# A change to a kernel

A Trainium2 kernel in raw Bass. Each change is traced through the code before it is run; then its result is given, and at the end why.

## The inputs

The reference program's inputs, by name, type and shape:

~~~text
x: float32 [3125, 256]
src: int32 [53125]
dst: int32 [53125]
edge_attr_10: float32 [53125, 10]
edge_attr_4: float32 [53125, 4]
edge_attr_64: float32 [53125, 64]
L0_gnn_W1l: float32 [512, 256]
L0_gnn_b1: float32 [512]
L0_gnn_W1r: float32 [512, 256]
L0_gnn_W2l: float32 [256, 512]
L0_gnn_b2: float32 [256]
L0_gnn_W2r: float32 [256, 512]
L1_gnn_W1: float32 [256, 576]
L1_gnn_b1: float32 [256]
L1_gnn_W2: float32 [256, 256]
L1_gnn_b2: float32 [256]
L1_gnn_W_ih: float32 [768, 256]
L1_gnn_b_ih: float32 [768]
L1_gnn_W_hh: float32 [768, 256]
L1_gnn_b_hh: float32 [768]
L2_gnn_eps: float32 [1]
L2_gnn_W1: float32 [256, 512]
L2_gnn_b1: float32 [512]
L2_gnn_W2: float32 [512, 256]
L2_gnn_b2: float32 [256]
L2_gnn_gamma: float32 [256]
L2_gnn_beta: float32 [256]
L3_gnn_w_00_0: float32 [64, 64]
L3_gnn_w_11_0: float32 [64, 64]
L3_gnn_w_01_1: float32 [64, 64]
L3_gnn_w_10_1: float32 [64, 64]
L3_gnn_fc_w1: float32 [10, 64]
L3_gnn_fc_w2: float32 [64, 1]
~~~

## The kernel

This version passes the check below. Parts that the changes do not touch are left out, as marked.

~~~python
from contextlib import ExitStack
import concourse.bass as bass
from concourse import mybir
F32 = mybir.dt.float32
I32 = mybir.dt.int32
ALU = mybir.AluOpType
ACT = mybir.ActivationFunctionType
AX = mybir.AxisListType
ds = bass.ds
P = 128
N_NODES = 3125
N_EDGES = 53125
D = 256
# ... lines 14 to 16 left out
RAD = 10
NT = -(-N_NODES // P)
NP = NT * P
LAST = N_NODES - (NT - 1) * P
GT = 8
RING = 2 * GT
TURNS = -(-N_EDGES // (P * RING))
ET = TURNS * RING
# ... lines 25 to 27 left out
ROWS = NP + P
# ... lines 29 to 31 left out
NB = 5
NTURNS = NT // NB
TMP = RING * SLOT // NB
GRP = GT * P
EQS = 4
MATRICES = 2 * EQS
# ... lines 38 to 44 stand in the diff
COEF = ALPHA * SILU_NORM / 8.0 / 4.0
PLAIN, GRU, ANG = range(3)
def gnn_program(nc, t_in, out):
    ctx = ExitStack()
    with ctx:
# ... lines 50 to 67 left out
        ident = sb("ident", [P, P])
# ... lines 69 to 80 left out
        rel = sb("rel", [P, ET])
# ... lines 82 to 101 left out
        hT = sb("hT", [P, 2 * NP])
# ... lines 103 to 118 left out
        qwin = sb("qwin", [P, 2, D])
# ... lines 120 to 128 left out
        inv_deg = sb("inv_deg", [P, NT])
        st = sb("st", [P, NB, 6])
        mv = sb("mv", [P, NB, 2])
        std = sb("std", [P, NB])
        rstd = sb("rstd", [P, NB])
        eps = sb("eps", [P, 1])
# ... lines 135 to 141 stand in the diff
        w1c = sb("w1c", [ED, D])
        fc1 = sb("fc1", [2 * RAD, 2 * MUL])
        fc2 = sb("fc2", [2 * MUL, 2])
        silu = z[:, :, :].rearrange("p a b -> p (a b)")[:, 0:GRP]
# ... lines 146 to 151 stand in the diff
            return ring[:, s * SLOT + a:s * SLOT + b]
        def tmp(j, a, b):
            return ring[:, j * TMP + a:j * TMP + b]
# ... lines 155 to 160 left out
        s_local = sem("s_local")
# ... lines 162 to 183 left out
        s_eq_act = sem("s_eq_act")
# ... lines 185 to 219 left out
        s_w = sem("s_w")
        s_wx = sem("s_wx")
        s_lnst, s_lnmv, s_lnrs, s_lnc = (sem(f"s_ln{q}") for q in ("st", "mv", "rs", "c"))
        s_sd = sem("s_sd")
        s_h = sem("s_h")
        s_tr = sem("s_tr")
        s_trc = sem("s_trc")
        s_tr2 = sem("s_tr2")
        s_trc2 = sem("s_trc2")
        s_m1, s_m2, s_m3 = (sem(f"s_m{q}") for q in (1, 2, 3))
        s_a1, s_a2, s_a3 = (sem(f"s_a{q}") for q in (1, 2, 3))
        s_v = [sem(f"s_v{q}") for q in range(8)]
        s_st = [sem(f"s_st{j}") for j in range(NB)]
# ... lines 233 to 235 left out
        s_bn = sem("s_bn")
# ... lines 237 to 239 left out
        def done(q, i, j):
            return NB + NT * q + NB * i + j + 1
        def freed(q, i, j):
            return NT * q + NB * i + j + 1
# ... lines 244 to 247 left out
        def node(i, j, width):
            return ds((NB * i + j) * width, width)
        def hT_at(i, j):
            return hT[:, :].rearrange("p (c n) -> p c n", c=2)[:, :, node(i, j, P)]
# ... lines 252 to 254 left out
        def pair(ap):
            return ap.rearrange("p (c n) -> p c n", c=2)
        def waited(eng):
            eng.sem_inc(s_waited[eng.engine], 1)
        NODE_TURNS = (0, NTURNS)
# ... lines 260 to 264 left out
        def stored(turns):
            return 16 + 16 * turns
# ... lines 267 to 272 left out
        def _(sp):
# ... lines 274 to 419 left out
            def gru_loads():
                for h in range(2):
                    gru_half(0, h)
                with sp.Fori(1, TURNS) as i:
                    for h in range(2):
                        sp.wait_ge(s_geq, RING * i - RING + GT * (h + 1))
                        waited(sp)
# ... lines 427 to 431 left out
                    sp.dma_start(table_gh[ds(i * P - P, P), :], gh_now).then_inc(s_ghst, 16)
# ... lines 433 to 440 left out
            sp.wait_ge(s_ghst, 16 * (NT + 1))
            def load_sums(i):
# ... lines 443 to 461 stand in the diff
            sp.wait_ge(s_m3, done(0, NTURNS - 1, NB - 1))
            sp.dma_start(wt[:, 0:1024], t_in["L2_w1"]).then_inc(s_w, 16)
            sp.dma_start(wt[:, 1024:2048], t_in["L2_w2"]).then_inc(s_w, 16)
# ... lines 465 to 471 stand in the diff
            with sp.Fori(*NODE_TURNS) as i:
                for j in range(NB):
                    sp.wait_ge(s_tr, freed(4, i, j))
                    sp.dma_start(tmp(j, 1280, 1536), table3[node(i, j, P), :]).then_inc(s_hin[j], 16)
            sp.wait_ge(s_a2, done(3, NTURNS - 1, NB - 1))
            sp.dma_start(wt[:, 0:1024], t_in["L3_w"]).then_inc(s_w, 16)
            with sp.Fori(*NODE_TURNS) as i:
                for j in range(NB):
                    sp.wait_ge(s_a2, done(4, i, j))
                    sp.dma_start(table4[node(i, j, P), :], tmp(j, 512, 1024)).then_inc(s_st[j], 16)
# ... lines 482 to 488 left out
            sp.dma_start(out[(NT - 1) * P:N_NODES, :], x[0:LAST, (NT - 1) * D:NT * D]).then_inc(s_end, 16)
            sp.wait_ge(s_end, 16 * (NTURNS + 1))
        @block.gpsimd
        def _(pool):
# ... lines 493 to 583 left out
            with pool.Fori(*NODE_TURNS) as i:
                for c in range(1, CHAINS):
                    for j in range(NB):
# ... lines 587 to 590 left out
                        waited(pool)
                        pool.dma_start(sums_at(j), sums_src[c][node(i, j, P), :],
                                       accum_op=ALU.add).then_inc(s_sums_add[j], 16)
            for j in range(NB):
                pool.wait_ge(s_st[j], stored(NTURNS * 4))
            dst_pass(3)
            for j in range(NB):
                pool.wait_ge(s_st[j], stored(NTURNS * 5))
            dst_pass(4)
        @block.scalar
        def _(act):
            for s in (s_h, s_a1, s_a2, s_a3, s_trc2):
# ... lines 603 to 606 left out
                act.sem_inc(s, 2)
# ... lines 608 to 628 stand in the diff
                act.wait_ge(s_g[v], landed(4, i, general))
                nc.scalar.activation(slot(v, 0, D), slot(v, 0, D), ACT.Copy,
                                     scale=coef_now[:, v // GT, 4 * (v % GT):4 * (v % GT) + 1]).then_inc(s_weigh, 1)
            def radial_hidden(i, h, first_bank):
                act.wait_ge(s_rad_m, group(0, i, h))
                act.wait_ge(s_rad_o, group(0, i, h - 2))
                nc.scalar.activation(silu[:, h * 512:h * 512 + 512], bank[first_bank + h][:, :], ACT.Silu,
                                     scale=RAD ** -0.5).then_inc(s_rad_a, 1)
# ... lines 637 to 643 left out
            def dst_pass(p):
# ... lines 645 to 664 left out
                with act.Else():
# ... lines 666 to 669 left out
                    def one_hot(i, v):
                        act.wait_ge(s_sum, tile(d, i, v - MATRICES))
                        nc.scalar.activation(matrix(v), iota_row[:, 0:P], ACT.Abs, scale=-1.0,
                                             bias=recv_now[:, v // GT, v % GT:v % GT + 1]).then_inc(s_abs, 1)
                        act.wait_ge(s_abs, (RING * i + v) // 2 + 1)
                        nc.scalar.activation(matrix(v), matrix(v), ACT.Relu, scale=-1.0,
                                             bias=ones[:, 0:1]).then_inc(s_eq_act, 1)
# ... lines 677 to 700 left out
            with act.Fori(*NODE_TURNS) as i:
                for j in range(NB):
                    act.wait_ge(s_tr, done(1, i, j))
                    act.wait_ge(s_m1, freed(0, i, j))
                    nc.scalar.copy(extra[:, j * D:j * D + D], bank[j][:, 0:256]).then_inc(s_trc2, 1)
                for j in range(NB):
                    act.wait_ge(s_hsum, done(0, i, j))
                    act.wait_ge(s_m2, freed(0, i, j))
                    act.wait_ge(s_st2[j], 16 + 16 * i)
                    nc.scalar.activation(tmp(j, 1024, 1536), tmp(j, 512, 1024), ACT.Relu).then_inc(s_a1, 1)
                for j in range(NB):
                    act.wait_ge(s_m2, done(0, i, j))
# ... lines 713 to 729 stand in the diff
                nc.scalar.activation(z[:, v % EQS, 0:D], z[:, v % EQS, 0:D], ACT.Relu).then_inc(s_z, 1)
# ... lines 731 to 748 left out
                    nc.scalar.copy(gh_now[:, 2 * D:3 * D], bank[7][:, 0:D]).then_inc(s_ghc, 1)
# ... lines 750 to 756 stand in the diff
                    nc.scalar.copy(tmp(j, 1024, 1280), bank[j][:, 0:256])
                    nc.scalar.copy(cnt_row[0:1, j, :], bank[j][0:1, 256:384]).then_inc(s_trc2, 1)
# ... lines 759 to 764 stand in the diff
                for j in range(NB):
# ... lines 766 to 773 stand in the diff
                    act.wait_ge(s_tr, done(4, i, j))
                    act.wait_ge(s_m1, freed(2, i, j))
                    nc.scalar.copy(tmp(j, 1024, 1280), bank[j][:, 0:256]).then_inc(s_trc2, 1)
                for j in range(NB):
                    act.wait_ge(s_m1, done(2, i, j))
                    for c in range(4):
                        mm = nc.scalar.activation(tmp(j, 512 + c * P, 512 + c * P + P), bank[j][:, c * P:c * P + P],
                                                  ACT.Relu, bias=wb[:, c:c + 1])
                    mm.then_inc(s_a1, 1)
                for j in range(NB):
                    act.wait_ge(s_m2, done(3, i, j))
                    for c in range(2):
                        mm = nc.scalar.activation(hT[:, ds(c * NP + (NB * i + j) * P, P)], bank[j][:, c * P:c * P + P],
                                                  ACT.Identity, bias=wb[:, 4 + c:5 + c])
# ... lines 788 to 811 stand in the diff
            for s in (s_tr, s_tr2, s_m1, s_m2, s_m3):
# ... lines 813 to 818 left out
            def transposes(j, src_at):
# ... lines 820 to 825 stand in the diff
            mm.then_inc(s_grp_pe, 1)
# ... lines 827 to 837 stand in the diff
                d = DST_PASSES[p]
# ... lines 839 to 842 left out
                if p == 4 and not general and v % 2:
                    pe.wait_ge(s_eq_act, GT * i + v // 2 + 1 + GT)
# ... lines 845 to 1041 left out
            pe.wait_ge(s_w, 16 * 21)
            with pe.Fori(*NODE_TURNS) as i:
                for j in range(NB):
                    pe.wait_ge(s_v[1], done(3, i, j))
                    pe.wait_ge(s_a2, freed(3, i, j))
                    transposes(j, 0).then_inc(s_tr, 1)
# ... lines 1048 to 1054 left out
                for j in range(NB):
                    pe.wait_ge(s_a1, done(2, i, j))
                    for o in range(2):
                        for c in range(4):
                            mm = pe.matmul(bank[j][:, o * P:o * P + P], wt[:, 1024 + c * D + o * P:1024 + c * D + o * P + P],
# ... lines 1060 to 1080 stand in the diff
            V = nc.vector
            V.memset(zero[:, :], 0.0)
            V.memset(ones[:, :], 1.0)
            V.memset(eps[:, :], EPS)
            V.memset(z[:, :, D:AW], 1.0)
            V.memset(outs[:, :, :], 0.0).then_inc(s_const_v, 1)
            for s in (s_lnst, s_lnmv, s_lnc, s_trc, s_hsum, *s_v[1:8]):
# ... lines 1088 to 1095 left out
            V.tensor_scalar(ident[:, :], iota_row[:, 0:P], iota_p[:, 0:1], None, ALU.is_equal)
            V.tensor_scalar(lower[:, :], iota_row[:, 0:P], iota_p[:, 0:1], None, ALU.is_lt).then_inc(s_const_v, 1)
            dve.wait_ge(s_load, LOADS)
# ... lines 1099 to 1104 stand in the diff
            dve.wait_ge(s_grp_pe, 1)
# ... lines 1106 to 1108 left out
            for c in range(2):
                V.tensor_scalar(gdiag[:, c, :], ident[0:NG, 0:NG], gmc[:, c:c + 1], None, ALU.mult).then_inc(s_grp, 1)
# ... lines 1111 to 1114 left out
            V.tensor_scalar(gbp[:, :], gbase[:, 0, :], iota_p[:, 0:1], None, ALU.add).then_inc(s_grp, 1)
            V.tensor_tensor(gwidth[:, :], gbase[:, 1, :], gbase[:, 0, :], ALU.subtract).then_inc(s_grp, 1)
# ... lines 1117 to 1120 left out
            V.tensor_scalar(local_f[:, :], gspan[:, :], float(WIN), None, ALU.is_lt).then_inc(s_grp, 1)
# ... lines 1122 to 1151 stand in the diff
                                ALU.is_equal).then_inc(s_deq, 1)
            def dup_count(q, i, v):
# ... lines 1154 to 1156 left out
                V.tensor_tensor_reduce(eq[:, v % EQS, 3, :], eq[:, v % EQS, 2, :], lower[:, :], 1.0, 0.0,
                                       ALU.mult, ALU.add, dup_col[:, v:v + 1]).then_inc(s_dcnt, 1)
                if v == RING - 1:
                    dve.wait_ge(s_dcnt, tile(q, i, v))
                    V.tensor_copy(dup[:, ds(RING * i, RING)], dup_col[:, :]).then_inc(s_dcol, 1)
            def dup_end(q, before, idx_f, sidx):
                dve.wait_ge(s_dcol, TURNS * (q + 1) + 1)
                V.tensor_scalar(dup[:, :], dup[:, :], 0.5, None, ALU.is_gt).then_inc(s_sidx, 1)
                V.tensor_scalar(spare, idx_f[:, :], -1.0, dump[:, 0:1], ALU.mult, ALU.add).then_inc(s_sidx, 1)
# ... lines 1166 to 1168 left out
                V.tensor_tensor(sidx, spare, idx_f[:, :], ALU.add).then_inc(s_sidx, 1)
                dve.wait_ge(s_sidx, before + 4)
            def duplicates_dst():
                with dve.Fori(*EDGE_TURNS) as i:
                    for h in range(2):
                        dve.wait_ge(s_rows_d[h], 16 * (i + 1))
                        for v in range(GT * h, GT * h + GT):
# ... lines 1176 to 1181 stand in the diff
            with dve.Else():
                V.tensor_tensor(rel[:, :].rearrange("p (g u) -> p g u", u=GT), grouped,
                                gbase[:, 0, :].unsqueeze(2).to_broadcast([P, NG, GT]), ALU.subtract).then_inc(s_sidx, 1)
# ... lines 1185 to 1197 left out
            def indices(p, k, sidx, second, last):
                i, h = k
                if sidx is not None:
                    V.tensor_copy(scatter_idx[:, h, :], sidx[:, ds(RING * i + GT * h, GT)])
                if last:
                    dve.sem_inc(s_gidx, 1)
                    return
                if p == 2:
                    dve.wait_ge(s_zadd, tile(0, i, GT * h - 1))
                elif p < 4:
                    dve.wait_ge(s_sum, tile(DST_PASSES[p], i, GT * h - 1))
                if second:
                    V.tensor_copy(gather_idx2[:, 1 - h, :], dst_i[:, ds(RING * i + GT * h + GT, GT)])
                V.tensor_copy(gather_idx[:, 1 - h, :], src_i[:, ds(RING * i + GT * h + GT, GT)]).then_inc(s_gidx, 1)
            def messages(i, v):
                for m in range(3):
                    for w in range(v, v + 4):
# ... lines 1215 to 1222 left out
                        V.scalar_tensor_tensor(into, part, coef_now[:, w // GT, k:k + 1], into,
                                               ALU.mult, ALU.add).then_inc(s_msg, 1)
            def dst_pass(p):
# ... lines 1226 to 1237 left out
                def extra_group(i, h, first_bank, last=False):
                    if p == 1 and h == 1 and not last:
                        dve.wait_ge(s_r2, i + 1)
                        V.tensor_tensor(x[:, ds(i * D, D)], x[:, ds(i * D, D)], bank[first_bank][:, 0:D], ALU.add
# ... lines 1242 to 1247 stand in the diff
                                      bank[first_bank + 2 + h][:, 0:GT].rearrange("p (u b) -> p u b", b=2)).then_inc(s_rad, 1)
                def receivers(i, h, of):
                    if p == 4:
                        V.tensor_copy(coef_now[:, h, :], coef_f[:, ds((RING * i + GT * h) * 4, GT * 4)]).then_inc(s_coefs, 1)
                    V.tensor_copy(recv_now[:, h, :], of[:, ds(RING * i + GT * h, GT)]).then_inc(s_recv, 1)
                    dve.wait_ge(s_recv, NG * d + 2 * i + h + 1)
                    if p == 4:
                        dve.wait_ge(s_coefs, group(0, i, h))
# ... lines 1256 to 1277 left out
                with dve.Else():
                    dve.wait_ge(s_sidx, 1)
                    def add_window(i, h):
                        low = dve.value_load(glo_i[0:1, ds(2 * i + h, 1)], min_val=0, max_val=NT - 1)
                        dve.wait_ge(s_shifted, group(d, i, h))
                        dve.wait_ge(s_added, group(d, i, h - 1))
                        for b in range(2):
                            at = agg[:, ds((low + b) * AW, w)]
                            mm = V.tensor_tensor(at, at, bank[6 + b][:, 0:w], ALU.add)
                        mm.then_inc(s_added, 1)
# ... lines 1288 to 1297 stand in the diff
                                if p < 4 or v % 2 == 0:
                                    dve.wait_ge(s_sum, tile(d, i, v - MATRICES))
                                    V.tensor_scalar(matrix(v), iota_row[:, 0:P],
                                                    recv_now[:, h, v % GT:v % GT + 1], None, ALU.is_equal).then_inc(s_eq, 1)
# ... lines 1302 to 1310 stand in the diff
                    turn(TURNS - 1, last=True)
# ... lines 1312 to 1314 left out
                if p == 3:
                    dve.wait_ge(s_rad, group(0, TURNS - 1, 1))
                    V.scalar_tensor_tensor(coef[:, :, :], coef[:, :, :], COEF,
                                           radial[:, :].unsqueeze(2).to_broadcast([P, ET, 4]),
# ... lines 1319 to 1326 left out
            for j in range(NB):
                dve.wait_ge(s_st[j], stored(NTURNS))
# ... lines 1329 to 1334 left out
            V.reciprocal(inv_deg[:, :], inv_deg[:, :]).then_inc(s_v[0], 1)
            dve.wait_ge(s_v[0], 1)
            dve.wait_ge(s_w, 16 * 5)
            with dve.Fori(*NODE_TURNS) as i:
                for j in range(NB):
                    dve.wait_ge(s_tr, freed(1, i, j))
                    V.tensor_scalar(tmp(j, 0, 256), agg[:, ds((NB * i + j) * AW, D)], inv_deg[:, ds(NB * i + j, 1)], None,
                                    ALU.mult).then_inc(s_v[1], 1)
                for j in range(NB):
                    dve.wait_ge(s_hin[j], 16 * (i + 1))
                    dve.wait_ge(s_m1, done(0, i, j))
                    V.tensor_tensor(tmp(j, 512, 1024), tmp(j, 512, 1024), bank[j][:, :], ALU.add).then_inc(s_hsum, 1)
            for j in range(NB):
                dve.wait_ge(s_st[j], stored(NTURNS * 2))
                dve.wait_ge(s_st2[j], 16 + 16 * NTURNS)
            make_ready(1)
# ... lines 1351 to 1373 stand in the diff
            make_ready(2)
# ... lines 1375 to 1416 left out
            with dve.Fori(*NODE_TURNS) as i:
# ... lines 1418 to 1421 left out
                for j in range(NB):
                    dve.wait_ge(s_a2, done(2, i, j))
                    V.tensor_tensor(extra[:, j * D:j * D + D], extra[:, j * D:j * D + D], tmp(j, 512, 768),
                                    ALU.mult).then_inc(s_v[2], 1)
                for j in range(NB):
                    dve.wait_ge(s_v[2], done(2, i, j))
                    dve.wait_ge(s_m3, done(0, i, j))
                    V.tensor_tensor(extra[:, j * D:j * D + D], extra[:, j * D:j * D + D], bank[j][:, 0:256],
                                    ALU.add).then_inc(s_v[3], 1)
                for j in range(NB):
                    dve.wait_ge(s_a3, done(0, i, j))
                    V.tensor_tensor(h1_at(j), h1_at(j), tmp(j, 256, 512), ALU.subtract).then_inc(s_v[6], 1)
                for j in range(NB):
                    V.tensor_tensor(x[:, node(i, j, D)], x[:, node(i, j, D)], tmp(j, 256, 512), ALU.add)
                    dve.wait_ge(s_v[6], done(0, i, j))
                    V.tensor_tensor(h1_at(j), h1_at(j), tmp(j, 768, 1024), ALU.mult).then_inc(s_v[7], 1)
                for j in range(NB):
                    dve.wait_ge(s_v[7], done(0, i, j))
                    V.tensor_tensor(x[:, node(i, j, D)], x[:, node(i, j, D)], h1_at(j), ALU.add).then_inc(s_v[5], 1)
                def first(j):
                    dve.wait_ge(s_v[5], done(0, i, j))
                ln(2, i, first)
# ... lines 1444 to 1465 stand in the diff
            mm.then_inc(s_bn, 1)
            dve.wait_ge(s_bn, 3)
            dve.wait_ge(s_bnsd, 1)
            V.reciprocal(bncol[:, 0, :], bncol[:, 2, :]).then_inc(s_bn, 1)
            dve.wait_ge(s_bn, 4)
            V.tensor_tensor(bncol[:, 1, :], bncol[:, 0, :], wb[:, 6:8], ALU.mult).then_inc(s_bn, 1)
            dve.wait_ge(s_bn, 5)
            dve.wait_ge(s_w, 16 * 22)
            for c in range(2):
# ... lines 1475 to 1493 stand in the diff
            dst_pass(4)
            dve.wait_ge(s_phase, 5)
            for c in range(NTURNS):
                to = x[:, c * NB * D:(c + 1) * NB * D].rearrange("p (k d) -> p k d", d=D)
                of = agg[:, c * NB * AW:(c + 1) * NB * AW].rearrange("p (k w) -> p k w", w=AW)
                V.tensor_tensor(to[:, :, 0:MUL], to[:, :, 0:MUL], of[:, :, 0:MUL], ALU.add)
                for m in range(3):
                    vec = to[:, :, MUL + m:D:3]
                    mm = V.tensor_tensor(vec, vec, of[:, :, MUL + m * MUL:2 * MUL + m * MUL], ALU.add)
                mm.then_inc(s_fin, 1)
def kernel(**inputs):
# ... lines 1505 to 1507 left out
    def get(name):
        return np.asarray(inputs[name])
# ... lines 1510 to 1515 left out
    def column(b):
        return np.ascontiguousarray(b.reshape(-1, P).T)
# ... lines 1518 to 1530 left out
    arrays = {
# ... lines 1532 to 1547 left out
        "L1_b1": get("L1_gnn_b1").reshape(1, D),
        "L1_w2": chunks(get("L1_gnn_W2").T),
        "L1_b2": get("L1_gnn_b2").reshape(1, D),
        "L1_wih": chunks(get("L1_gnn_W_ih").T),
        "L1_whh": chunks(get("L1_gnn_W_hh").T),
        "L1_b_ih": get("L1_gnn_b_ih").reshape(1, 3 * D),
        "L1_b_hh": get("L1_gnn_b_hh").reshape(1, 3 * D),
        "L2_w1": chunks(get("L2_gnn_W1")),
        "L2_w2": chunks(get("L2_gnn_W2")),
# ... lines 1557 to 1563 stand in the diff
        "fc_w2": twice(get("L3_gnn_fc_w2")),
    }
    nc = bacc.Bacc("TRN2", target_bir_lowering=False, num_devices=1)
    t_in = {}
    for name, a in arrays.items():
        t_in[name] = nc.dram_tensor(f"in_{name}", a.shape, mybir.dt.from_np(a.dtype), kind="ExternalInput").ap()
    out = nc.dram_tensor("out", (N_NODES, D), F32, kind="ExternalOutput").ap()
# ... lines 1571 to 1573 left out
~~~

## The check

Each version is built for the chip and then run in the instruction-level simulator with its race detector on. The run must end, and the outputs must be finite and agree with the reference within bounds. A version can fail by a data race, a semaphore race, a deadlock, NaN or inf, wrong values, a read of memory that it has not written, or a refusal by the build. The simulator fills memory that was never written with NaN and refuses most reads of bytes that still belong to an earlier tile.

## Change 1, to the kernel above

~~~diff
--- before.py
+++ after.py
@@ -38,7 +38,7 @@
 CHAINS = 4
 OUTS = 8
 ZEROS = 4
-BNC = 125
+BNC = N_NODES // NT
 EPS = 1e-5
 SILU_NORM = 1.679177
 ALPHA = (2.0 * MUL) ** -0.5
@@ -135,7 +135,7 @@
         cnt_row = sb("cnt_row", [1, NB, P])
         wt = sb("wt", [P, 4096])
         wb = sb("wb", [P, 272])
-        bnst = qwin[:, :, :].rearrange("p a b -> p (a b)")[:, 0:12 * (N_NODES // BNC)].rearrange(
+        bnst = qwin[:, :, :].rearrange("p a b -> p (a b)")[:, 0:12 * NT].rearrange(
             "p (c b s) -> p c b s", c=2, s=6)
         bnmv = sb("bnmv", [P, 2, 2])
         bncol = sb("bncol", [P, 3, 2])
@@ -146,6 +146,8 @@
         recv_now = sb("recv_now", [P, 2, GT])
         coef_now = sb("coef_now", [P, 2, 4 * GT])
         bank = [ctx.enter_context(nc.psum_tensor(f"bank{b}", [P, 512], F32)) for b in range(8)]
+        def output_at(j):
+            return bank[5 + j // 2][:, j % 2 * D:j % 2 * D + D]
         def matrix(v):
             return eq[:, v % EQS, v // EQS % 2, :]
         def slot(s, a, b):
@@ -443,19 +445,22 @@
                 for j in range(NB):
                     sp.wait_ge(s_tr, freed(3, i, j))
                     sp.dma_start(sums_at(j), sums_src[0][node(i, j, P), :]).then_inc(s_sums_in[j], 16)
-            def gru_phase(i, last=False):
+            def load_h(i):
                 for j in range(NB):
                     sp.wait_ge(s_v[5], freed(0, i, j))
                     sp.dma_start(tmp(j, 512, 1024), table_gh[node(i, j, P), 0:2 * D]).then_inc(s_hin[j], 16)
                     sp.dma_start(extra[:, j * D:j * D + D], table_gh[node(i, j, P), 2 * D:3 * D]).then_inc(s_hin[j], 16)
                     sp.dma_start(h1_at(j), table_h1[node(i, j, P), :]).then_inc(s_hin[j], 16)
+            def gru_phase(i, last=False):
                 if not last:
                     load_sums(i + 1)
+                    load_h(i + 1)
                 for j in range(NB):
                     sp.wait_ge(s_h, done(2, i, j))
                     sp.dma_start(table3[node(i, j, P), :], tmp(j, 256, 512)).then_inc(s_st[j], 16)
             load_sums(0)
             sp.wait_ge(s_phase, 3)
+            load_h(0)
             with sp.Fori(0, NTURNS - 1) as i:
                 gru_phase(i)
             gru_phase(NTURNS - 1, last=True)
@@ -465,7 +470,7 @@
             sp.dma_start(wb[:, 0:4], t_in["L2_b1"]).then_inc(s_w, 16)
             sp.dma_start(wb[:, 4:6], t_in["L2_b2"]).then_inc(s_w, 16)
             sp.dma_start(wb[:, 6:8], t_in["L2_gamma"]).then_inc(s_w, 16)
-            sp.dma_start(wb[:, 8:10], t_in["L2_beta"]).then_inc(s_w, 16)
+            sp.dma_start(wb[:, 16:16 + D], t_in["L2_beta"].to_broadcast([P, D])).then_inc(s_w, 16)
             sp.dma_start(wb[:, 10:11], t_in["L2_eps"].to_broadcast([P, 1])).then_inc(s_w, 16)
             dst_pass(3)
             sp.wait_ge(s_phase, 4)
@@ -608,21 +613,22 @@
             for s in (s_ghc, s_uc):
                 act.sem_inc(s, 1)
             act.sem_inc(s_eq_act, GT)
-            def ln_out(q, i, j, store, users=()):
-                if j == 0:
-                    act.wait_ge(s_lnmv, done(q, i, NB - 1))
-                    nc.scalar.activation(std[:, :], mv[:, :, 1], ACT.Sqrt, bias=eps[:, 0:1]).then_inc(s_sd, 1)
-                    act.wait_ge(s_lnrs, NTURNS * q + i + 1)
-                act.wait_ge(s_lnc, done(q, i, j))
-                if store:
-                    act.wait_ge(s_st[j], stored(store[0] + i))
-                for s, n in users:
-                    act.wait_ge(s, n)
-                nc.scalar.activation(tmp(j, 256, 512), tmp(j, 0, 256), ACT.Copy,
-                                     scale=rstd[:, j:j + 1]).then_inc(s_h, 1)
+            def deviations(q, i):
+                act.wait_ge(s_lnmv, done(q, i, NB - 1))
+                nc.scalar.activation(std[:, :], mv[:, :, 1], ACT.Sqrt, bias=eps[:, 0:1]).then_inc(s_sd, 1)
+            def normed(q, i, store=None, users=()):
+                act.wait_ge(s_lnrs, NTURNS * q + i + 1)
+                for j in range(NB):
+                    act.wait_ge(s_lnc, done(q, i, j))
+                    if store is not None:
+                        act.wait_ge(s_st[j], stored(store + i))
+                    for sem_, q_ in users:
+                        act.wait_ge(sem_, freed(q_, i, j))
+                    nc.scalar.activation(tmp(j, 256, 512), tmp(j, 0, 256), ACT.Copy,
+                                         scale=rstd[:, j:j + 1]).then_inc(s_h, 1)
             with act.Fori(*NODE_TURNS) as i:
-                for j in range(NB):
-                    ln_out(0, i, j, (0,), [(s_tr, freed(0, i, j))])
+                deviations(0, i)
+                normed(0, i, 0, [(s_tr, 0)])
             act.wait_ge(s_local, 1)
             local = act.value_load(local_i[0:1, 0:1], min_val=0, max_val=1)
             def weigh(i, v, general):
@@ -713,17 +719,22 @@
                     act.wait_ge(s_st[j], stored(NTURNS + i))
                     nc.scalar.copy(tmp(j, 256, 512), bank[j][:, 0:256]).then_inc(s_a2, 1)
             dst_pass(1)
-            with act.Fori(*NODE_TURNS) as i:
-                for j in range(NB):
-                    ln_out(1, i, j, (2 * NTURNS,), [(s_tr, freed(2, i, j))])
+            def edge_tables(i, last=False):
+                normed(1, i, 2 * NTURNS, [(s_tr, 2)])
                 for j in range(NB):
                     act.wait_ge(s_tr, done(2, i, j))
                     act.wait_ge(s_m2, freed(1, i, j))
                     nc.scalar.copy(tmp(j, 1024, 1280), bank[j][:, 0:256]).then_inc(s_trc2, 1)
+                if not last:
+                    deviations(1, i + 1)
                 for j in range(NB):
                     act.wait_ge(s_m2, done(1, i, j))
                     act.wait_ge(s_st2[j], 16 + 16 * NTURNS + 32 * i)
                     nc.scalar.copy(tmp(j, 512, 768), bank[j][:, 0:256]).then_inc(s_a2, 1)
+            deviations(1, 0)
+            with act.Fori(0, NTURNS - 1) as i:
+                edge_tables(i)
+            edge_tables(NTURNS - 1, last=True)
             act.wait_ge(s_ready, 3)
             def relu(i, v):
                 act.wait_ge(s_zadd, tile(0, i, v))
@@ -750,7 +761,7 @@
             with act.Fori(0, NT) as i:
                 gru_edges(i)
             gru_edges(NT, products=False)
-            with act.Fori(*NODE_TURNS) as i:
+            def gru_phase(i, first=False):
                 for j in range(NB):
                     act.wait_ge(s_tr, done(3, i, j))
                     act.wait_ge(s_m3, freed(0, i, j))
@@ -759,6 +770,9 @@
                 for j in range(NB):
                     act.wait_ge(s_m1, done(1, i, j))
                     nc.scalar.copy(tmp(j, 1024, 1280), bank[j][:, 0:256]).then_inc(s_a1, 1)
+                if not first:
+                    deviations(2, i - 1)
+                    normed(2, i - 1)
                 for j in range(NB):
                     act.wait_ge(s_v[1], done(2, i, j))
                     nc.scalar.activation(tmp(j, 512, 1024), tmp(j, 512, 1024), ACT.Sigmoid).then_inc(s_a2, 1)
@@ -766,8 +780,11 @@
                     act.wait_ge(s_v[3], done(0, i, j))
                     act.wait_ge(s_st[j], stored(3 * NTURNS + i))
                     nc.scalar.activation(tmp(j, 256, 512), extra[:, j * D:j * D + D], ACT.Tanh).then_inc(s_a3, 1)
-                for j in range(NB):
-                    ln_out(2, i, j, None)
+            gru_phase(0, first=True)
+            with act.Fori(1, NTURNS) as i:
+                gru_phase(i)
+            deviations(2, NTURNS - 1)
+            normed(2, NTURNS - 1)
             dst_pass(3)
             with act.Fori(*NODE_TURNS) as i:
                 for j in range(NB):
@@ -788,24 +805,22 @@
                     mm.then_inc(s_a2, 1)
             act.wait_ge(s_bn, 3)
             nc.scalar.activation(bncol[:, 2, :], bnmv[:, :, 1], ACT.Sqrt, bias=eps[:, 0:1]).then_inc(s_bnsd, 1)
-            with act.Fori(*NODE_TURNS) as i:
-                for j in range(NB):
-                    act.wait_ge(s_v[1], done(4, i, j))
-                    act.wait_ge(s_st[j], stored(4 * NTURNS + i))
-                    for c in range(2):
-                        mm = nc.scalar.activation(tmp(j, 512 + c * P, 512 + c * P + P), tmp(j, 1024 + c * P, 1024 + c * P + P),
-                                                  ACT.Identity, bias=wb[:, 8 + c:9 + c])
-                    mm.then_inc(s_a1, 1)
-                for j in range(NB):
-                    ln_out(3, i, j, None, [(s_tr2, freed(0, i, j))])
+            def message_tables(i, last=False):
+                normed(3, i, None, [(s_tr2, 0)])
                 for j in range(NB):
                     act.wait_ge(s_tr2, done(0, i, j))
                     act.wait_ge(s_m2, freed(4, i, j))
                     nc.scalar.copy(tmp(j, 1280, 1536), bank[j][:, 0:256]).then_inc(s_trc2, 1)
+                if not last:
+                    deviations(3, i + 1)
                 for j in range(NB):
                     act.wait_ge(s_m2, done(4, i, j))
                     act.wait_ge(s_st[j], stored(4 * NTURNS + i))
                     nc.scalar.copy(tmp(j, 512, 1024), bank[j][:, :]).then_inc(s_a2, 1)
+            deviations(3, 0)
+            with act.Fori(0, NTURNS - 1) as i:
+                message_tables(i)
+            message_tables(NTURNS - 1, last=True)
             dst_pass(4)
         @block.tensor
         def _(pe):
@@ -820,6 +835,11 @@
                 for c in range(2):
                     mm = pe.transpose(bank[j][:, c * P:c * P + P], tmp(j, src_at + c * P, src_at + c * P + P), ident[:, :])
                 return mm
+            with pe.Fori(*NODE_TURNS) as i:
+                for j in range(NB):
+                    pe.wait_ge(s_h, done(0, i, j))
+                    pe.wait_ge(s_trc, freed(0, i, j))
+                    transposes(j, 256).then_inc(s_tr, 1)
             pe.wait_ge(s_grp, 2)
             for c in range(2):
                 mm = pe.transpose(bank[7][0:NG, c * P:c * P + P], gmm[:, c, :], ident[:, :])
@@ -827,11 +847,6 @@
             pe.wait_ge(s_grp, 6)
             pe.matmul(bank[7][:, 256:256 + 2 * NG], ones[0:NG, :], gdiag[:, :, :].rearrange("p a b -> p (a b)"),
                       start=True, stop=True).then_inc(s_grp_pe, 1)
-            with pe.Fori(*NODE_TURNS) as i:
-                for j in range(NB):
-                    pe.wait_ge(s_h, done(0, i, j))
-                    pe.wait_ge(s_trc, freed(0, i, j))
-                    transposes(j, 256).then_inc(s_tr, 1)
             pe.wait_ge(s_local, 1)
             local = pe.value_load(local_i[0:1, 0:1], min_val=0, max_val=1)
             def product(p, i, v, to, start, stop, general=False):
@@ -1060,21 +1075,31 @@
                                            tmp(j, 512 + c * P, 512 + c * P + P), start=(c == 0), stop=(c == 3))
                     mm.then_inc(s_m2, 1)
             pe.wait_ge(s_wx, 2)
-            with pe.Fori(*NODE_TURNS) as i:
-                for j in range(NB):
-                    pe.wait_ge(s_a1, done(3, i, j))
+            def turn_output(i):
+                for j in range(NB):
+                    pe.wait_ge(s_v[1], done(4, i, j))
+                    pe.wait_ge(s_v[2], freed(1, i, NB - 1))
+                    for c in range(2):
+                        mm = pe.transpose(output_at(j)[:, c * P:c * P + P],
+                                          tmp(j, 1024 + c * P, 1024 + c * P + P), ident[:, :])
+                    mm.then_inc(s_tr, 1)
+            def message_tables(i, last=False):
+                for j in range(NB):
+                    pe.wait_ge(s_h, done(3, i, j))
                     pe.wait_ge(s_a2, freed(4, i, j))
-                    transposes(j, 512).then_inc(s_tr, 1)
-                for j in range(NB):
-                    pe.wait_ge(s_h, done(3, i, j))
-                    pe.wait_ge(s_v[2], done(3, i, j))
                     transposes(j, 256).then_inc(s_tr2, 1)
+                if not last:
+                    turn_output(i + 1)
                 for j in range(NB):
                     pe.wait_ge(s_trc2, done(4, i, j))
                     for c in range(2):
                         mm = pe.matmul(bank[j][:, :], tmp(j, 1280 + c * P, 1280 + c * P + P),
                                        wt[:, c * 512:c * 512 + 512], start=(c == 0), stop=(c == 1))
                     mm.then_inc(s_m2, 1)
+            turn_output(0)
+            with pe.Fori(0, NTURNS - 1) as i:
+                message_tables(i)
+            message_tables(NTURNS - 1, last=True)
             dst_pass(4)
         @block.vector
         def _(dve):
@@ -1099,6 +1124,33 @@
             V.tensor_copy(src_f[:, :], src_i[:, :])
             V.tensor_copy(dst_f[:, :], dst_i[:, :]).then_inc(s_cast, 1)
             dve.wait_ge(s_cast, 1)
+            def ln(q, i, first=None):
+                for j in range(NB):
+                    if first:
+                        first(j)
+                        waited(dve)
+                    V.bn_stats(st[:, j, :], x[:, node(i, j, D)]).then_inc(s_lnst, 1)
+                dve.wait_ge(s_lnst, done(q, i, NB - 1))
+                waited(dve)
+                for j in range(NB):
+                    V.bn_aggr(mv[:, j, :], st[:, j, :]).then_inc(s_lnmv, 1)
+                for j in range(NB):
+                    dve.wait_ge(s_lnmv, done(q, i, j))
+                    dve.wait_ge(s_h, freed(q, i, j))
+                    V.tensor_scalar(tmp(j, 0, 256), x[:, node(i, j, D)], mv[:, j, 0:1], 0.0,
+                                    ALU.subtract, ALU.max).then_inc(s_lnc, 1)
+                dve.wait_ge(s_sd, NTURNS * q + i + 1)
+                V.reciprocal(rstd[:, :], std[:, :]).then_inc(s_lnrs, 1)
+            for j in range(NB):
+                dve.wait_ge(s_st[j], 16)
+            def keep_transposed(i):
+                for j in range(NB):
+                    dve.wait_ge(s_tr, done(0, i, j))
+                    V.tensor_copy(hT_at(i, j), pair(bank[j][:, 0:256])).then_inc(s_trc, 1)
+            ln(0, 0)
+            with dve.Fori(0, NTURNS - 1) as i:
+                ln(0, i + 1)
+                keep_transposed(i)
             grouped = dst_f[:, :].rearrange("p (g u) -> p g u", u=GT)
             V.tensor_reduce(gmm[:, 0, :], grouped, AX.X, ALU.min).then_inc(s_grp, 1)
             V.tensor_reduce(gmm[:, 1, :], grouped, AX.X, ALU.max).then_inc(s_grp, 1)
@@ -1122,30 +1174,7 @@
             V.scalar_tensor_tensor(goff[:, :], glo_i[:, :], -float(P), gbp[:, :], ALU.mult, ALU.add).then_inc(s_grp, 1)
             dve.wait_ge(s_grp, 13)
             V.tensor_copy(local_i[:, :], local_f[:, :]).then_inc(s_local, 1)
-            def ln(q, i, first=None):
-                for j in range(NB):
-                    if first:
-                        first(j)
-                        waited(dve)
-                    V.bn_stats(st[:, j, :], x[:, node(i, j, D)]).then_inc(s_lnst, 1)
-                dve.wait_ge(s_lnst, done(q, i, NB - 1))
-                waited(dve)
-                for j in range(NB):
-                    V.bn_aggr(mv[:, j, :], st[:, j, :]).then_inc(s_lnmv, 1)
-                for j in range(NB):
-                    dve.wait_ge(s_lnmv, done(q, i, j))
-                    dve.wait_ge(s_h, freed(q, i, j))
-                    V.tensor_scalar(tmp(j, 0, 256), x[:, node(i, j, D)], mv[:, j, 0:1], 0.0,
-                                    ALU.subtract, ALU.max).then_inc(s_lnc, 1)
-                dve.wait_ge(s_sd, NTURNS * q + i + 1)
-                V.reciprocal(rstd[:, :], std[:, :]).then_inc(s_lnrs, 1)
-            for j in range(NB):
-                dve.wait_ge(s_st[j], 16)
-            with dve.Fori(*NODE_TURNS) as i:
-                ln(0, i)
-                for j in range(NB):
-                    dve.wait_ge(s_tr, done(0, i, j))
-                    V.tensor_copy(hT_at(i, j), pair(bank[j][:, 0:256])).then_inc(s_trc, 1)
+            keep_transposed(NTURNS - 1)
             def dup_matrix(q, i, v, rows, idx_f):
                 dve.wait_ge(s_dcnt, tile(q, i, v - EQS))
                 V.tensor_scalar(eq[:, v % EQS, 2, :], rows[:, v * P:v * P + P], idx_f[:, ds(RING * i + v, 1)], None,
@@ -1176,6 +1205,7 @@
                             dup_matrix(0, i, v, rows_a, dst_f)
                             dup_count(0, i, v)
                 dup_end(0, 0, dst_f, sidx_dst)
+            dve.wait_ge(s_local, 1)
             local = dve.value_load(local_i[0:1, 0:1], min_val=0, max_val=1)
             with dve.If(local == 0):
                 duplicates_dst()
@@ -1242,6 +1272,8 @@
                                         ).then_inc(s_v[2], 1)
                         dve.wait_ge(s_v[2], NB + i + 1)
                         V.tensor_tensor(x[:, ds(i * D, D)], x[:, ds(i * D, D)], wb[:, 0:256], ALU.add).then_inc(s_v[4], 1)
+                    if p == 3 and h == 1 and not last:
+                        V.tensor_tensor(x[:, ds(i * D, D)], x[:, ds(i * D, D)], wb[:, 16:16 + D], ALU.add).then_inc(s_v[4], 1)
                     if p == 3:
                         dve.wait_ge(s_rad_o, group(0, i, h))
                         V.tensor_copy(radial[:, ds(RING * i + GT * h, GT)].rearrange("p (b u) -> p u b", b=2),
@@ -1288,10 +1320,9 @@
                     def turn(i, first=False, last=False):
                         for h in range(2):
                             g = 2 * i + h
-                            indices(p, (i, h), None, False, last and h == 1)
-                            if p == 4:
-                                dve.wait_ge(s_eq_act, GT * i + GT // 2 * (h + 1))
-                            receivers(i, h, rel)
+                            if p < 4:
+                                indices(p, (i, h), None, False, last and h == 1)
+                                receivers(i, h, rel)
                             V.tensor_scalar(shift[:, h, :], iota_row[:, :], goff[:, ds(g, 1)], None,
                                             ALU.is_equal).then_inc(s_shift, 1)
                             for v in range(GT * h, GT * h + GT):
@@ -1302,9 +1333,17 @@
                                 extra_tile(i, v, False)
                                 if p == 4 and v % 4 == 3:
                                     messages(i, v - 3)
+                                if p == 4 and v % GT == 3 and not (last and h == 1):
+                                    dve.wait_ge(s_eq_act, GT * i + GT // 2 * (h + 2))
+                                    receivers(i + h, 1 - h, rel)
+                            if p == 4 and not (last and h == 1):
+                                indices(p, (i + h, 1 - h), None, False, last and h == 0)
                             if not (first and h == 0):
                                 add_window(i, h - 1)
                             extra_group(i, h, 0, last)
+                    if p == 4:
+                        indices(p, (0, 0), None, False, False)
+                        receivers(0, 0, rel)
                     turn(0, first=True)
                     with dve.Fori(1, TURNS - 1) as i:
                         turn(i)
@@ -1351,23 +1390,28 @@
             dst_pass(1)
             dve.wait_ge(s_phase, 2)
             dve.wait_ge(s_w, 16 * 7)
-            with dve.Fori(*NODE_TURNS) as i:
-                def aggregate(j):
+            def second_norm(i):
+                for j in range(NB):
                     k = NB * i + j
                     V.scalar_tensor_tensor(x[:, node(i, j, D)], agg[:, ds(k * AW, D)], inv_deg[:, ds(k, 1)],
                                            x[:, node(i, j, D)], ALU.mult, ALU.add).then_inc(s_v[1], 1)
-                for j in range(NB):
-                    aggregate(j)
                 def first(j):
                     dve.wait_ge(s_v[1], done(1, i, j))
                 ln(1, i, first)
+            def edge_tables(i, last=False):
                 for j in range(NB):
                     dve.wait_ge(s_trc2, done(1, i, j))
                     V.tensor_copy(hT_at(i, j), pair(bank[j][:, 0:256])).then_inc(s_trc, 1)
+                if not last:
+                    second_norm(i + 1)
                 for j in range(NB):
                     dve.wait_ge(s_a2, done(1, i, j))
                     dve.wait_ge(s_st2[j], 16 + 16 * NTURNS + 32 * i)
                     V.tensor_tensor(tmp(j, 768, 1024), bank[j][:, 256:512], wb[:, 0:256], ALU.add).then_inc(s_v[2], 1)
+            second_norm(0)
+            with dve.Fori(0, NTURNS - 1) as i:
+                edge_tables(i)
+            edge_tables(NTURNS - 1, last=True)
             for j in range(NB):
                 dve.wait_ge(s_st[j], stored(NTURNS * 3))
                 dve.wait_ge(s_st2[j], 16 + 48 * NTURNS)
@@ -1444,22 +1488,31 @@
             for j in range(NB):
                 dve.wait_ge(s_st[j], stored(NTURNS * 4))
             make_ready(3)
+            dve.wait_ge(s_w, 16 * 21)
             dst_pass(3)
             dve.wait_ge(s_phase, 4)
             dve.wait_ge(s_w, 16 * 21)
             V.tensor_scalar(wb[:, 10:11], wb[:, 10:11], 1.0, None, ALU.add).then_inc(s_bn, 1)
             dve.wait_ge(s_bn, 1)
-            with dve.Fori(*NODE_TURNS) as i:
+            def mix(i):
                 for j in range(NB):
                     dve.wait_ge(s_hin[j], 16 * (4 * NTURNS + i + 1))
                     dve.wait_ge(s_tr, freed(4, i, j))
                     V.scalar_tensor_tensor(tmp(j, 0, 256), tmp(j, 1280, 1536), wb[:, 10:11], agg[:, ds((NB * i + j) * AW, D)],
                                            ALU.mult, ALU.add).then_inc(s_v[1], 1)
-            dve.wait_ge(s_a2, done(3, NTURNS - 1, NB - 1))
-            for c in range(2):
-                for b in range(N_NODES // BNC):
-                    mm = V.bn_stats(bnst[:, c, b, :], hT[:, c * NP + b * BNC:c * NP + (b + 1) * BNC])
-            mm.then_inc(s_bn, 1)
+            def statistics(i):
+                dve.wait_ge(s_a2, done(3, i, NB - 1))
+                waited(dve)
+                for c in range(2):
+                    for b in range(NB):
+                        mm = V.bn_stats(bnst[:, c, ds(NB * i + b, 1), :].rearrange("p b s -> p (b s)"),
+                                        hT[:, ds(c * NP + (NB * i + b) * BNC, BNC)])
+                return mm
+            mix(0)
+            with dve.Fori(1, NTURNS) as i:
+                mix(i)
+                statistics(i - 1)
+            statistics(NTURNS - 1).then_inc(s_bn, 1)
             dve.wait_ge(s_bn, 2)
             for c in range(2):
                 mm = V.bn_aggr(bnmv[:, c, :], bnst[:, c, :, :].rearrange("p b s -> p (b s)"))
@@ -1475,19 +1528,26 @@
                 mm = V.tensor_scalar(wt[:, c * 512 + D:c * 512 + D + 3 * MUL], wt[:, c * 512 + D:c * 512 + D + 3 * MUL],
                                      3.0 ** -0.5, None, ALU.mult)
             mm.then_inc(s_wx, 1)
-            with dve.Fori(*NODE_TURNS) as i:
-                for j in range(NB):
-                    dve.wait_ge(s_a1, freed(3, i, j))
+            def batch_norm(i):
+                for j in range(NB):
+                    dve.wait_ge(s_tr, freed(5, i, j))
                     for c in range(2):
                         mm = V.tensor_scalar(tmp(j, 1024 + c * P, 1024 + c * P + P), hT[:, ds(c * NP + (NB * i + j) * P, P)],
                                              bnmv[:, c, 0:1], bncol[:, 1, c:c + 1], ALU.subtract, ALU.mult)
                     mm.then_inc(s_v[1], 1)
-                for j in range(NB):
-                    dve.wait_ge(s_tr, done(5, i, j))
-                    V.tensor_tensor(x[:, node(i, j, D)], x[:, node(i, j, D)], bank[j][:, 0:256], ALU.add).then_inc(s_v[2], 1)
+            def fourth_norm(i):
+                dve.wait_ge(s_tr, done(5, i, NB - 1))
+                for j in range(NB):
+                    V.tensor_tensor(x[:, node(i, j, D)], x[:, node(i, j, D)], output_at(j), ALU.add).then_inc(s_v[2], 1)
                 def first(j):
                     dve.wait_ge(s_v[2], done(3, i, j))
                 ln(3, i, first)
+            dve.wait_ge(s_v[4], done(1, NTURNS - 1, NB - 1))
+            batch_norm(0)
+            with dve.Fori(0, NTURNS - 1) as i:
+                fourth_norm(i)
+                batch_norm(i + 1)
+            fourth_norm(NTURNS - 1)
             for j in range(NB):
                 dve.wait_ge(s_st[j], stored(NTURNS * 5))
             make_ready(4)
@@ -1557,7 +1617,7 @@
         "L2_b1": column(get("L2_gnn_b1")),
         "L2_b2": column(get("L2_gnn_b2")),
         "L2_gamma": column(get("L2_gnn_gamma")),
-        "L2_beta": column(get("L2_gnn_beta")),
+        "L2_beta": get("L2_gnn_beta").reshape(1, D),
         "L2_eps": get("L2_gnn_eps").reshape(1, 1),
         "L3_w": chunks(w4),
         "fc_w1": twice(get("L3_gnn_fc_w1")),
~~~

### Trace

1. The diff, hunk by hunk:
- `BNC = N_NODES // NT`; the `bnst` extent is `12 * NT`.
- `output_at(j)` is added over banks 5 to 7.
- SP: `load_h` is split from `gru_phase` and issued a turn ahead. Beta goes to `wb[:, 16:16 + D]`, broadcast.
- ACT: `ln_out` becomes `deviations` and `normed`, and edge, GRU and message phases are pipelined. The beta activation and its `s_a1` go.
- PE: node transposes move before the group work, and `turn_output` uses banks 5 to 7.
- DVE: `ln` moves up, `keep_transposed(NTURNS - 1)` comes after the group work, and a wait on `s_local` is added.
- DVE pass 3 adds beta to `x` (`s_v[4]`). Pass 4 prefetches receivers and indices.
- DVE edge tables, statistics, batch norm and fourth norm are software pipelined.
- Host: beta is shaped (1, D).

2. Constants. NT = 25, NTURNS = 5, NB = 5, NP = 3200, TURNS = 26. `BNC` = 125 as before, and `bnst` has 300 of the 512 columns of `qwin`. `wb` has 272 columns, and 16 + 256 = 272 fits exactly.

3. Beta. Does the wide DMA land before use? The seven L2 loads bring `s_w` to 16*21 (L3_w makes 22), and DVE waits for `16 * 21` before `dst_pass(3)`. SP issues them after `s_m3 done(0,4,4)`, before its own pass 3, so no cycle forms. Pass 3 adds at h = 1 for i = 0..24, since turn 25 is last: 25 node tiles, each once. `s_v[4]`: 5 initial, 25 in pass 1, 25 in pass 3 = 55, and `done(1,4,4)` = 5+25+20+4+1 = 55. Closed.

4. First norm. DVE runs `ln(0,0)`, then `ln(0,i+1); keep_transposed(i)` for i = 0..3. `ln(0,2)` needs `s_h` of turn 1. ACT's turn 1 needs PE's turn 0, which needs only the initial `s_trc`. At i = 3, ACT's turn 3 needs PE's turn 2, whose `s_trc` wait is met by `keep_transposed(1)`. PE's turn 4 needs 20+j+1 with 25 present after `keep_transposed(3)`, so PE reaches the group work before the last keep. The group product writes bank 7, while the unread transposes are in banks 0 to 4. SP's early lines, which decide whether its stores come before any wait on `s_local`, are left out.

5. Shared statistics buffers. Can `deviations(q, i+1)` overwrite `std` still being inverted? ACT has waited on `s_lnrs` of turn i in `normed`. Can `rstd` be overwritten under ACT? DVE waits `s_h, freed(q,i,j)` for all five j before the reciprocal. `mv` is guarded by `s_sd`. All closed.

6. Edge phase. DVE now runs `second_norm(i + 1)` between the `s_trc` copies and the reads of `bank[j][:, 256:512]`. It needs `s_sd` of i+1, which ACT gives after `s_trc2` and before waiting on `s_m2`; no cycle. ACT's `normed(1,i+1)` waits for the store and the old transpose. PE's transposes of i+1 must still wait for the DVE read of bank j in turn i; DVE's program order alone no longer gives that through `s_h`. The PE lines are left out, so whether they wait on `s_v[2]` is not shown.

7. GRU. ACT's `gru_phase(1)` gives `s_sd` of turn 0 after `s_tr done(3,1,j)` and `s_m1 done(1,1,j)`. DVE waits in `ln(2,0)` meanwhile. SP issued `load_sums(1)` before it waits for `s_h` of turn 0, so PE can be fed. `load_h(1)` waits `s_v[5] freed(0,1,j)` = `done(0,0,j)`, after the last read of gates, `extra` and `h1_at`. Tanh writes `tmp(j,256,512)` only after `stored(15+i)`, covering the previous turn's store, which follows `normed`. Turn 4 is normed after the loop. The definition of `h1_at` is left out, so overlap with `tmp(j,0,256)` cannot be judged.

8. Statistics. `statistics(i)` reads per half columns 625i to 625i+625. ACT has written up to 640(i+1) by `s_a2 done(3,i,4)`. For i = 4 the end is 3125 ≤ 3200. ACT writing turn i+1 starts at 640(i+1), above the range being read. Blocks 5i+b cover 0..24. `s_bn` becomes 2 on the last one. `mix(1)` waits on PE's turn 0, which does not need statistics. Closed.

9. Output banks. `output_at`: j = 0,1 bank 5; 2,3 bank 6; 4 bank 7. DVE waits for `s_tr done(5,i,NB-1)` before any read, so PE does not write one half while DVE reads the other, which the Trainium skill's PSUM page calls a collision. For the next turn, PE waits `s_v[2], freed(1,i,NB-1)` = 30+5i. Is that too small? `s_v[2]` is already 80 here and turn i-1's last read is 80+5i, so this wait holds nothing back. The other wait is `s_v[1], done(4,i,j)`, from `batch_norm(i)`. DVE issues that after `fourth_norm(i-1)`, whose `first(j)` waits `s_v[2] done(3,i-1,j)` for every j. The reads had therefore completed, and the order holds. At most one operand of the add is in PSUM.

10. Message phase cycle. PE at i: transposes, `turn_output(i+1)`, then `s_m2`. `turn_output(i+1)` needs `batch_norm(i+1)`, behind `fourth_norm(i)`, which needs `s_sd` of i. ACT gave that in its turn i-1, or in `deviations(3,0)`. ACT's `deviations(3,i+1)` needs `turn_output(i+1)` and not `s_m2` of i. Bank j reuse has `s_a2 freed(4,i,j)`. `tmp(j,1024,1280)` reuse has `s_tr freed(5,i,j)` for i ≥ 1; for i = 0 that is 126+j, equal to `done(4,4,j)` and so already met, and the order comes from DVE's wait for `s_a2 done(3,4,4)` in `statistics(4)`. Closed.

11. Pass 4. Group g = 2i+h. At v%8 = 3 the wait is 4g+8, which is the 8 initial plus groups 0..g-1, and `recv_now[:, 1-h]` was last used by g-1. ACT's last one-hot of g-1 needs `s_sum` of g-2's last tile; DVE has already waited at v = 2 for a sum of g-1, so there is no cycle. `receivers(i+h, 1-h)` is group g+1, and `s_recv` counts agree. `coef_now` for g-1 was also read by `weigh`; the wait of `messages` on it is left out. `indices` runs once before the loop and 51 times in it: 52 as before, the last only incrementing. It follows the messages of group g, as it did formerly at the start of g+1.

12. Semaphores. `s_a1` loses its fourth phase, and both its users, DVE `freed(3)` and PE `done(3)`, are gone. `s_h`, `s_sd`, `s_lnrs` and `s_tr` advance in the same totals.

13. Weighing. No printed line gives a failure. The riskiest access is PE's rewriting of banks 5 to 7 with an ineffective `s_v[2]` wait; it is closed by `s_v[1] done(4,i,j)` behind `dve.wait_ge(s_v[2], done(3, i, j))`. What remains is a possible race in unseen edge or GRU lines. The forecast is a pass.

Verdict before the run: it passes the check (chance of passing: 69 in 100).

### Result

The version passed the check.

## Why change 1 passed

A near version deadlocked:

~~~text
DeadlockException: Deadlock detected!
simulate(): machine quiescent with 14 timeline(s) still parked — deadlock:
  Core 0: PE waits for DVE, DVE waits for PE.
  The program has branches, so an instruction said to be still to come may never run.
  Core 0: PE is stuck at I-7693 (Matmult, kernel.py:840): s_grp (Sem104) is 0 and must be >= 2. DVE I-11254 (TensorReduce, kernel.py:1155) would add 1, but comes 16 instructions after I-17700, where DVE is stuck; 12 more instructions would add to it.
[cut]
~~~

From that version to this one:

~~~diff
--- before.py
+++ after.py
@@ -836,4 +836,9 @@
                     mm = pe.transpose(bank[j][:, c * P:c * P + P], tmp(j, src_at + c * P, src_at + c * P + P), ident[:, :])
                 return mm
+            with pe.Fori(*NODE_TURNS) as i:
+                for j in range(NB):
+                    pe.wait_ge(s_h, done(0, i, j))
+                    pe.wait_ge(s_trc, freed(0, i, j))
+                    transposes(j, 256).then_inc(s_tr, 1)
             pe.wait_ge(s_grp, 2)
             for c in range(2):
@@ -843,9 +848,4 @@
             pe.matmul(bank[7][:, 256:256 + 2 * NG], ones[0:NG, :], gdiag[:, :, :].rearrange("p a b -> p (a b)"),
                       start=True, stop=True).then_inc(s_grp_pe, 1)
-            with pe.Fori(*NODE_TURNS) as i:
-                for j in range(NB):
-                    pe.wait_ge(s_h, done(0, i, j))
-                    pe.wait_ge(s_trc, freed(0, i, j))
-                    transposes(j, 256).then_inc(s_tr, 1)
             pe.wait_ge(s_local, 1)
             local = pe.value_load(local_i[0:1, 0:1], min_val=0, max_val=1)
@@ -1206,4 +1206,5 @@
                             dup_count(0, i, v)
                 dup_end(0, 0, dst_f, sidx_dst)
+            dve.wait_ge(s_local, 1)
             local = dve.value_load(local_i[0:1, 0:1], min_val=0, max_val=1)
             with dve.If(local == 0):
~~~

The change was most exposed in the first norm. DVE now runs `ln(0, i + 1)` and `keep_transposed(i)` for i = 0..3 before its first group reduction. `keep_transposed(0)` waits for `s_tr`, `done(0, 0, j)`, which only PE's node transposes raise.

In the near version PE still stood at `pe.wait_ge(s_grp, 2)` ahead of those transposes. The message gives `s_grp` as 0, and the TensorReduce that would add to it lies 16 instructions beyond DVE's stuck I-17700. That instruction is likely the `s_tr` wait of `keep_transposed(0)`, since the message does not name it.

The passing version puts PE's transpose loop before the group work. Its five turns need `s_trc` up to `freed(0, 4, 4)` = 25. That is the initial 5 plus 20 from `keep_transposed(0)` to `keep_transposed(3)`, all before DVE's reductions, so each side reaches the group work. The deciding rule comes from the code: two in-order streams must meet their mutual waits in compatible order. Before the change, group work came first on both engines.

The added `dve.wait_ge(s_local, 1)` orders `V.tensor_copy(local_i[:, :], local_f[:, :])` before DVE's own load of `local_i`. The Trainium skill's VectorE page says the pipeline drain does not make a same-engine read after write safe. The effect of omitting only that wait is not run.

On a chip. No chip run of this version is shown, and a pass in the simulator leaves that open.

The trace in hindsight. The forecast was right. Step 4 decided it: it follows the new DVE loop against PE's moved transposes and counts 25 present for turn 4, which recounts correctly. Step 1 lists the `s_local` wait, but no later step examines it.

Step 9 also holds: `s_v[2]` is already 80 against a wait of 30+5i, and `batch_norm(i)` supplies the order.

Step 4's SP order, step 6's PE wait before reusing bank j, step 7's `h1_at` and step 11's `messages` wait rested on left-out lines. The pass settles those doubts for the simulator only.

To carry over. When a loop on one engine is moved ahead of work that another engine waits for, check that the partner's matching loop precedes its wait, and count the semaphore to the last trip. Also check that a value the same engine wrote is waited for before it is loaded.
